# A change to a kernel

A Trainium2 kernel in Tile. Each change is traced through the code before it is run; then its result is given, and at the end why.

## The reference

~~~python
import numpy as np
import jax
import jax.numpy as jnp
def _softmax(x, axis=-1):
    return jax.nn.softmax(x, axis=axis)
def _gelu(x):
    return jax.nn.gelu(x, approximate=True)
def _silu(x):
    return jax.nn.silu(x)
def _sigmoid(x):
    return jax.nn.sigmoid(x)
def _layernorm(x, axis=-1, eps=1e-05):
    m = jnp.mean(x, axis=axis, keepdims=True)
    v = jnp.var(x, axis=axis, keepdims=True)
    return (x - m) / jnp.sqrt(v + eps)
def _scatter_add(tgt, idx, src, axis=0):
    return tgt.at[idx].add(src)
def _segment_sum(src, seg, n):
    return jax.ops.segment_sum(src, seg, n)
kernel_name = 'mk_gnn_ffn_d1_gnn_r8_ff7541'
def setup_inputs(seed: int=0):
    np.random.seed(seed)
    _w = jnp.asarray
    def _rec_inputs():
        import jax
        import jax.numpy as jnp
        _gk = jax.random.key(seed)
        x = -8.776e-05 + 1 * jax.random.normal(jax.random.fold_in(_gk, 1), (1250, 512), jnp.float32)
        _s = jax.random.randint(jax.random.fold_in(_gk, 2), (20000,), 0, 1250, jnp.int32)
        _d = jax.random.randint(jax.random.fold_in(_gk, 3), (20000,), 0, 1250, jnp.int32)
        _loop = jnp.arange(1250, dtype=jnp.int32)
        src = jnp.concatenate([_s, _d, _loop])
        dst = jnp.concatenate([_d, _s, _loop])
        _o = jnp.argsort(dst, stable=True)
        src = src[_o]
        dst = dst[_o]
        return (x, src, dst)
    x, src, dst = _rec_inputs()
    def _L0_gnn_setup():
        import jax, jax.numpy as jnp
        import numpy as np
        N, E, D = (1250, 20000, 512)
        def _graph_conv_max(x, src, dst, W_rel, b, W_root):
            agg = jax.ops.segment_max(x[src], dst, num_segments=N)
            agg = jnp.where(jnp.isfinite(agg), agg, 0.0)
            return agg @ W_rel.T + b + x @ W_root.T
        key = jax.random.key(seed)
        ks = jax.random.split(key, 8)
        x = jax.random.normal(ks[0], (N, D), dtype=jnp.float32)
        edge_index = jax.random.randint(ks[1], (2, E), 0, N, dtype=jnp.int64)
        s = 1.0 / np.sqrt(D)
        W1_rel = jax.random.uniform(ks[2], (D, D), jnp.float32, -s, s)
        b1 = jax.random.uniform(ks[3], (D,), jnp.float32, -s, s)
        W1_root = jax.random.uniform(ks[4], (D, D), jnp.float32, -s, s)
        W2_rel = jax.random.uniform(ks[5], (D, D), jnp.float32, -s, s)
        b2 = jax.random.uniform(ks[6], (D,), jnp.float32, -s, s)
        W2_root = jax.random.uniform(ks[7], (D, D), jnp.float32, -s, s)
        return {'x': x, 'edge_index': edge_index, 'W1_rel': W1_rel, 'b1': b1, 'W1_root': W1_root, 'W2_rel': W2_rel, 'b2': b2, 'W2_root': W2_root}
    _L0_gnn_all = _L0_gnn_setup()
    _L0_gnn_in = {k: v for k, v in _L0_gnn_all.items() if k in ('W1_rel', 'b1', 'W1_root', 'W2_rel', 'b2', 'W2_root')}
    del _L0_gnn_all
    def _L0_ffn_setup():
        import jax, jax.numpy as jnp
        import numpy as np
        B, T, D = (4, 1024, 512)
        E, F, CAP = (8, 256, 512)
        key = jax.random.key(seed)
        ks = jax.random.split(key, 6)
        s = 0.02
        return {'x': jax.random.normal(ks[0], (B, T, D), dtype=jnp.float32), 'Wr': jax.random.normal(ks[1], (D, E), dtype=jnp.float32) * s, 'W1': jax.random.normal(ks[2], (E, D, F), dtype=jnp.float32) * s, 'b1': jax.random.normal(ks[3], (E, F), dtype=jnp.float32) * s, 'W2': jax.random.normal(ks[4], (E, F, D), dtype=jnp.float32) * s, 'b2': jax.random.normal(ks[5], (E, D), dtype=jnp.float32) * s}
    _L0_ffn_all = _L0_ffn_setup()
    _L0_ffn_in = {k: v for k, v in _L0_ffn_all.items() if k in ('Wr', 'W1', 'b1', 'W2', 'b2')}
    del _L0_ffn_all
    return {'x': x, 'src': src, 'dst': dst, 'L0_gnn_W1_rel': _L0_gnn_in['W1_rel'], 'L0_gnn_b1': _L0_gnn_in['b1'], 'L0_gnn_W1_root': _L0_gnn_in['W1_root'], 'L0_gnn_W2_rel': _L0_gnn_in['W2_rel'], 'L0_gnn_b2': _L0_gnn_in['b2'], 'L0_gnn_W2_root': _L0_gnn_in['W2_root'], 'L0_ffn_Wr': _L0_ffn_in['Wr'], 'L0_ffn_W1': _L0_ffn_in['W1'], 'L0_ffn_b1': _L0_ffn_in['b1'], 'L0_ffn_W2': _L0_ffn_in['W2'], 'L0_ffn_b2': _L0_ffn_in['b2']}
def reference(x, src, dst, L0_gnn_W1_rel, L0_gnn_b1, L0_gnn_W1_root, L0_gnn_W2_rel, L0_gnn_b2, L0_gnn_W2_root, L0_ffn_Wr, L0_ffn_W1, L0_ffn_b1, L0_ffn_W2, L0_ffn_b2):
    import jax
    import jax.numpy as jnp
    def _L0_gnn_ref(x, edge_index, W1_rel, b1, W1_root, W2_rel, b2, W2_root):
        import jax, jax.numpy as jnp
        import numpy as np
        N, E, D = (1250, 20000, 512)
        def _graph_conv_max(x, src, dst, W_rel, b, W_root):
            agg = jax.ops.segment_max(x[src], dst, num_segments=N)
            agg = jnp.where(jnp.isfinite(agg), agg, 0.0)
            return agg @ W_rel.T + b + x @ W_root.T
        src, dst = (edge_index[0], edge_index[1])
        h = jax.nn.relu(_graph_conv_max(x, src, dst, W1_rel, b1, W1_root))
        h = jax.nn.relu(_graph_conv_max(h, src, dst, W2_rel, b2, W2_root))
        return h
    def _L0_ffn_ref(x, Wr, W1, b1, W2, b2):
        import jax, jax.numpy as jnp
        import numpy as np
        B, T, D = (4, 1024, 512)
        E, F, CAP = (8, 256, 512)
        Bb, Tt, Dd = x.shape
        N = Bb * Tt
        C = min(CAP, N)
        x_flat = x.reshape(N, Dd)
        logits = x_flat @ Wr
        probs = jax.nn.softmax(logits, axis=0)
        vals, idx = jax.lax.top_k(probs.T, C)
        selected = x_flat[idx]
        h = jax.nn.gelu(jnp.einsum('ecd,edf->ecf', selected, W1) + b1[:, None, :], approximate=False)
        out_e = jnp.einsum('ecf,efd->ecd', h, W2) + b2[:, None, :]
        weighted = vals[..., None] * out_e
        output = jnp.zeros_like(x_flat).at[idx.reshape(-1)].add(weighted.reshape(-1, Dd))
        return output.reshape(Bb, Tt, Dd)
    edge_index = jnp.stack([src, dst])
    x = x + _L0_gnn_ref(_layernorm(x, axis=-1), edge_index, L0_gnn_W1_rel, L0_gnn_b1, L0_gnn_W1_root, L0_gnn_W2_rel, L0_gnn_b2, L0_gnn_W2_root)
    x = x + _L0_ffn_ref(_layernorm(x, axis=-1)[None], L0_ffn_Wr, L0_ffn_W1, L0_ffn_b1, L0_ffn_W2, L0_ffn_b2)[0]
    return x
_drawn_inputs = setup_inputs
def setup_inputs(seed=0):
    import zlib
    import numpy as np
    out = dict(_drawn_inputs(seed))
    spreads = {}
    factors = {'L0_gnn_b1': 6.703,
     'L0_gnn_b2': 3.95,
     'L0_ffn_Wr': 8.0,
     'L0_ffn_W1': 8.0,
     'L0_ffn_b1': 64.0,
     'L0_ffn_W2': 8.0,
     'L0_ffn_b2': 64.0}
    for name, (base, spread) in spreads.items():
        noise = np.random.default_rng([zlib.crc32(name.encode()), seed]).standard_normal(out[name].shape)
        drawn = base * np.exp(spread * noise) if base else spread * noise
        out[name] = jnp.asarray(drawn.astype(out[name].dtype))
    for name, factor in factors.items():
        out[name] = (out[name] * factor).astype(out[name].dtype)
    return out
~~~

## The kernel

This version passes the check below. Parts that the changes do not touch are left out, as marked.

~~~python
from contextlib import ExitStack
import concourse.bass as bass
import concourse.tile as tile
from concourse import mybir
from concourse.bass import ds
from concourse.masks import make_identity
from concourse._compat import with_exitstack
F32 = mybir.dt.float32
I32 = mybir.dt.int32
BF16 = mybir.dt.bfloat16
AF = mybir.ActivationFunctionType
ALU = mybir.AluOpType
AX = mybir.AxisListType
PSUM = bass.MemoryType.PSUM
DRAM = bass.MemoryType.DRAM
P = 128
NEG = -3.0e38
NEGT = -1.0e30
# ... lines 19 to 28 left out
def fast_gnn(tc, ctx, sh, io, y_d):
    nc = tc.nc
    x, src, dst = io["x"], io["src"], io["dst"]
    ident, ones_row, ones_col = sh["ident"], sh["ones_row"], sh["ones_col"]
    TN, NT = sh["TN"], len(sh["rows"])
    N, D = x.shape
    KC = D // P
    LE = src.shape[1]
    NE = P * LE
    EPS = 1e-5
    BN, NB, BR = TN, NT, TN + 1
    C = NB * BR
# ... lines 41 to 46 stand in the diff
    G = 4
    FRW = max(w for w in range(64, 200) if NE % w == 0)
    NF = NE // FRW
    dram = ctx.enter_context(tc.tile_pool(name="fdram", bufs=1, space=DRAM))
    keep = ctx.enter_context(tc.tile_pool(name="fkeep", bufs=1))
    dve, act, pe, pool = (InOrder(tc, e) for e in (nc.vector, nc.scalar, nc.tensor, nc.gpsimd))
    key_d = dram.tile([1, NE + W], F32, name="key_d")
    table_d = [dram.tile([C + 2, D], F32, name=f"table{i}_d") for i in range(2)]
    root_d = [dram.tile([N, D], F32, name=f"root{i}_d") for i in range(2)]
    idx_d = dram.tile([NT, NR * TN], BF16, name="idx_d")
    rest_d = dram.tile([N, W], F32, name="rest_d")
    late_d = dram.tile([N, D], F32, name="ovf_d")
    acc = keep.tile([P, NT, D], F32, name="acc")
    ohs = keep.tile([P, NT, NR * TN], BF16, name="ohs")
    yT = ohs.rearrange("p t n -> p (t n)")[:, :2 * KC * N].bitcast(F32).rearrange("p (c n) -> p c n", c=KC)
    flag_i = keep.tile([1, 1], I32, name="flag_i")
    gctx = ctx.enter_context(ExitStack())
    gw = gctx.enter_context(tc.tile_pool(name="gw", bufs=1))
    gk = gctx.enter_context(tc.tile_pool(name="gwork", bufs=2))
    hp = gctx.enter_context(tc.tile_pool(name="hist", bufs=4))
    small = gctx.enter_context(tc.tile_pool(name="small", bufs=3))
    ps_t = gctx.enter_context(tc.tile_pool(name="ps_t", bufs=2, space=PSUM))
    ps_m = gctx.enter_context(tc.tile_pool(name="ps_m", bufs=2, space=PSUM))
    ps_q = gctx.enter_context(tc.tile_pool(name="ps_q", bufs=2, space=PSUM))
# ... lines 71 to 73 left out
    with nc.allow_non_contiguous_dma(reason="first of every row"):
        nc.sync.dma_start(fr_i, dst_q[:, 0:1].rearrange("q o -> o q"))
    scratch = hp.tile([P, G * D], F32, name="hb")
# ... lines 77 to 82 left out
    x_t = x.rearrange("(t p) d -> p t d", p=TN)
    for k, (t0, t1) in enumerate(((0, 3), (3, 6), (6, NT))):
        for p0, p1 in SPLIT:
# ... lines 86 to 91 stand in the diff
    q_i = gw.tile([P, NT], I32, name="q_i")
    first_i = gw.tile([P, NT], I32, name="first_i")
    slot_i = gw.tile([P, NT], I32, name="slot_i")
    nat_i = gw.tile([P, NT, K0], I32, name="nat_i")
    for whole in (q_i, first_i, slot_i, nat_i):
        pool.memset(whole, 0)
    iota_w = gw.tile([P, W], F32, name="iota_w")
    pool.iota(iota_w, pattern=[[1, W]], base=0, channel_multiplier=0,
              allow_small_or_imprecise_dtypes=True)
    bins = iota_w[:, :NBIN]
# ... lines 102 to 104 left out
    top_c = gw.tile([P, NB, R], F32, name="top_c")
    pool.iota(top_c, pattern=[[-BR, NB], [0, R]], base=C, channel_multiplier=0,
              allow_small_or_imprecise_dtypes=True)
# ... lines 108 to 118 stand in the diff
    pool.memset(last, 0.0)
    pool.memset(last[:, TN - 1:TN], 1.0)
    ones_b = gw.tile([P, TN], BF16, name="ones_b")
# ... lines 122 to 125 left out
                       pattern=[[1, TN]], channel_multiplier=-1)
    lim = gw.tile([P, NBIN], F32, name="lim")
# ... lines 128 to 155 stand in the diff
    fr_f = gw.tile([1, NF], F32, name="fr_f")
    dve.tensor_copy(fr_f, fr_i)
    pfr = ps_m.tile([P, D], F32, name="pm")
    pe.matmul(pfr[:TN, :NF], ones_row[:, :TN], fr_f, start=True, stop=True)
    dve.tensor_single_scalar(b_i, s_i, 1049, op=ALU.mult)
    dve.tensor_single_scalar(b_i, b_i, 17, op=ALU.logical_shift_right)
    dve.tensor_tensor(key, s_i, b_i, op=ALU.add)
    dve.tensor_scalar(key, key, -1.0, float(C), op0=ALU.mult, op1=ALU.add)
# ... lines 164 to 171 left out
    found = hp.tile([P, G * D], F32, name="hb").bitcast(I32)[:, :NT * FRW].rearrange(
# ... lines 173 to 183 left out
    dve.tensor_tensor(bad[:, 1:2], df[:, 0:1], plf, op=ALU.is_lt)
    nreal = gw.tile([P, 1], F32, name="nreal")
# ... lines 186 to 191 stand in the diff
        dve.bn_aggr(mvs[:TN, t, :], st[:TN])
    def spread(t0, t1):
        dve.tensor_scalar_add(rstd[:TN, t0:t1], mvs[:TN, t0:t1, 1], EPS)
# ... lines 195 to 203 stand in the diff
            pe.transpose(pt[:, c, :TN], rows[:, c * P:(c + 1) * P], ident[:TN, :TN])
# ... lines 205 to 217 stand in the diff
    def counted(t):
# ... lines 219 to 241 stand in the diff
        wins.append(win)
    pnx = ps_m.tile([P, D], F32, name="pm")
# ... lines 244 to 254 stand in the diff
    dve.tensor_scalar(pad[:TN], deg[:TN], 0.5, float(C), op0=ALU.is_lt, op1=ALU.add)
# ... lines 256 to 266 stand in the diff
        dve.scalar_tensor_tensor(keys[:TN], iota_w[:TN], deg[:TN, t:t + 1], wins[t][:TN],
                                 op0=ALU.is_lt, op1=ALU.mult)
        top = gk.tile([P, NB, 8], F32, name="top")
        for b in range(NB):
            cand = keys
            if b:
                cand = gk.tile([P, W], F32, name="cand")
                dve.scalar_tensor_tensor(cand[:TN], keys[:TN], float(C - BR * b), keys[:TN],
                                         op0=ALU.is_le, op1=ALU.mult)
            dve.max(top[:TN, b, :], cand[:TN])
        sel = gk.tile([P, NR], F32, name="sel")
        dve.tensor_max(sel[:TN].rearrange("p (b r) -> p b r", r=R), top[:TN, :, :R], none_c[:TN])
        loc = gk.tile([P, NR], F32, name="loc")
        dve.tensor_sub(loc[:TN], top_c[:TN].rearrange("p b r -> p (b r)"), sel[:TN])
        pt = ps_t.tile([P, KC, P], F32, name="pt")
        pe.transpose(pt[:NR, 0, :TN], loc[:TN], ident[:TN, :TN])
        lt = gk.tile([P, TN], BF16, name="lt")
        act.copy(lt[:NR, :], pt[:NR, 0, :TN])
        nc.sync.dma_start(idx_d[t:t + 1, :].rearrange("o (k n) -> (o k) n", n=TN), lt[:NR, :])
        nc.sync.dma_start(ohs[:BR, t, :], idx_d[t:t + 1, :].to_broadcast([BR, NR * TN]))
        cur = keys
        for k in list(range(0, NR - 8, 8)) + [NR - 8]:
            new = gk.tile([P, W], F32, name="new")
# ... lines 290 to 292 left out
        ov = gk.tile([P, 8], F32, name="ov")
        dve.max(ov[:TN], cur[:TN])
        dve.tensor_scalar(nat_i[:TN, t, :], ov[:TN, :K0], -1.0, pad[:TN, t:t + 1],
                          op0=ALU.mult, op1=ALU.add)
        dve.memset(ov[:, K0:], -1.0)
        dve.match_replace(out=rest[:TN, t, :], in_to_replace=ov[:TN], in_values=cur[:TN],
                          imm_value=0.0)
        dve.tensor_scalar(junk[:TN, :W], rest[:TN, t, :], 0.5, None, op0=ALU.is_gt, op1=ALU.add,
                          accum_out=left[:TN, t:t + 1])
# ... lines 302 to 350 stand in the diff
                      left[:TN].unsqueeze(2).to_broadcast([TN, NT, NBIN]), op=ALU.is_equal)
    cum = gw.tile([P, NT + 1, NBIN], BF16, name="cum")
# ... lines 353 to 358 stand in the diff
    nbt = NT * NBIN
    pe.matmul(pos[:TN, :nbt], lower_b[:TN, :], ohc[:TN].rearrange("p t k -> p (t k)"),
# ... lines 361 to 363 left out
    tot = gw.tile([P, NBIN], F32, name="tot")
    dve.tensor_copy(tot[:TN], ptot[:TN, :NBIN])
# ... lines 366 to 372 stand in the diff
    slot = gw.tile([P, NT], F32, name="slot")
    dve.reduce_sum(slot[:TN], at[:TN], axis=AX.X)
    dve.tensor_copy(slot_i[:TN], slot[:TN])
    puts = []
    for t in range(NT):
        put = pool.indirect_dma_start(
            out=rest_d[:, :], out_offset=bass.IndirectOffsetOnAxis(ap=slot_i[:TN, t:t + 1], axis=0),
            in_=rest[:TN, t, :], in_offset=None)
# ... lines 381 to 396 stand in the diff
        nk = -(-CAPS[i] // 8)
        ov = gk.tile([P, nk * 8], F32, name=f"lov{nk}")
        for k in range(nk):
            dve.max(ov[:TN, k * 8:k * 8 + 8], cur[:TN])
            if k + 1 < nk:
                new = gk.tile([P, W], F32, name="lnew")
                dve.match_replace(out=new[:TN], in_to_replace=ov[:TN, k * 8:k * 8 + 8],
                                  in_values=cur[:TN], imm_value=0.0)
                cur = new
# ... lines 406 to 544 stand in the diff
    nc = tc.nc
    x, src, dst = io["x"], io["src"], io["dst"]
    ident, ones_row, ones_col = sh["ident"], sh["ones_row"], sh["ones_col"]
    TN, rows = sh["TN"], sh["rows"]
    NT = len(rows)
    N, D = x.shape
    KC = D // P
    NP = NT * P
    LE = src.shape[1]
    NE = P * LE
    EPS = 1e-5
    G = 4
    keep = ctx.enter_context(tc.tile_pool(name="keep", bufs=1))
    dram = ctx.enter_context(tc.tile_pool(name="dram", bufs=1, space=DRAM))
    xs = keep.tile([P, NT, D], F32, name="xs")
    yT = keep.tile([P, KC, N], F32, name="yT")
    gctx = ctx.enter_context(ExitStack())
    keep = gctx.enter_context(tc.tile_pool(name="wkeep", bufs=1))
# ... lines 563 to 587 left out
    with tc.tile_pool(name="srt", bufs=1) as sp, tc.tile_pool(name="srt2", bufs=2) as sp2, \
            tc.tile_pool(name="srt_ps", bufs=1, space=PSUM) as pp:
# ... lines 590 to 622 left out
        pieces = [(c0, min(512, NP - c0)) for c0 in range(0, NP, 512)]
        dst_c = dst.rearrange("p j -> (p j)").rearrange("(c p) -> c p", p=P)
        src_c = src.rearrange("p j -> (p j)").rearrange("(c p) -> c p", p=P)
        def onehot(i):
# ... lines 627 to 630 left out
            oh = sp2.tile([P, NP], F32, name="oh")
# ... lines 632 to 638 left out
        with tc.For_i(0, n_trips, 1) as i:
            dc, oh = onehot(i)
# ... lines 641 to 644 left out
        with tc.For_i(0, n_trips, 1) as i:
            sc = sp2.tile([P, 1], I32, name="sc")
            nc.scalar.dma_start(sc, src_c[ds(i, 1), :].rearrange("o p -> p o"))
            dc, oh = onehot(i)
            tot = columns(oh, ones, "tot")
            ear = columns(oh, lower, "ear")
            at = sp2.tile([P, NP], F32, name="at")
# ... lines 652 to 663 left out
    with tc.tile_pool(name="seg", bufs=1) as sp, tc.tile_pool(name="seg2", bufs=2) as sp2, \
# ... lines 665 to 706 left out
        for t in range(NT):
# ... lines 708 to 711 left out
            row = sp2.tile([P, LE], F32, name="row")
# ... lines 713 to 722 left out
    ps_m = gctx.enter_context(tc.tile_pool(name="gps_m", bufs=3, space=PSUM))
    def normalized(t, dest):
        r = rows[t]
        st = small.tile([P, 6], F32, name="st")
# ... lines 727 to 742 left out
        weights = []
        for i, (rel, b, root) in enumerate(((io["w1_rel_t"], io["b1"], io["w1_root_t"]), (io["w2_rel_t"], io["b2"], io["w2_root_t"]))):
# ... lines 745 to 752 left out
        def root_part(layer, t):
            wroot, brow, _ = weights[layer]
            r = rows[t]
            pm = ps_m.tile([P, D], F32, name="pm")
            for c in range(KC):
                nc.tensor.matmul(pm[:r], yT[:, c, t * P:t * P + r], wroot[:, c, :],
                                 start=(c == 0), stop=False)
            nc.tensor.matmul(pm[:r], ones_row[:, :r], brow, start=False, stop=True)
            nc.scalar.copy(rootp[:r, t, :], pm[:r])
# ... lines 762 to 766 left out
                hb = hp.tile([P, G, D], F32, name="hb")
# ... lines 768 to 800 left out
        def conv(layer, t):
            flat = hist_d[layer].rearrange("p j d -> (p j) d")
            r = rows[t]
            ag = gk.tile([P, D], F32, name="ag", bufs=3)
            nc.gpsimd.indirect_dma_start(
                out=ag[:, :], out_offset=None, in_=flat,
                in_offset=bass.IndirectOffsetOnAxis(ap=end_i[:, t:t + 1], axis=0))
            nc.vector.tensor_scalar_mul(ag, ag, has[:, t:t + 1])
            agT = gk.tile([P, KC, P], F32, name="agT")
            transposed(t, ag, agT[:, :, :r])
            pm = ps_m.tile([P, D], F32, name="pm")
            for c in range(KC):
                nc.tensor.matmul(pm[:r], agT[:, c, :r], weights[layer][2][:, c, :],
                                 start=(c == 0), stop=(c == KC - 1))
            hs = gk.tile([P, D], F32, name="hs", bufs=3)
            nc.vector.tensor_add(hs[:r], pm[:r], rootp[:r, t, :])
            return hs
# ... lines 818 to 847 left out
def expert_choice(tc, ctx, sh, xs, yT, y_d, out):
    nc = tc.nc
    ident, node_tile, rows = sh["ident"], sh["TN"], sh["rows"]
    wr, fw1, fb1_t, fw2, fb2 = sh["wr"], sh["fw1"], sh["fb1_t"], sh["fw2"], sh["fb2"]
    E, D, F = fw1.shape
    N = out.shape[0]
    KC = D // P
    FC = F // P
    TN = node_tile
    NT = len(rows)
    CAP = min(512, N)
    R = P // E
# ... lines 860 to 867 left out
    ps_m = ctx.enter_context(tc.tile_pool(name="fps_m", bufs=3, space=PSUM))
# ... lines 869 to 884 left out
    for i, shift in enumerate((26, 22, 18, 14, 10, 6, 2, 0)):
# ... lines 886 to 903 left out
        pl = ps_m.tile([P, D], F32, name="pm")
# ... lines 905 to 920 left out
    def by_token(of, into, only=None):
# ... lines 922 to 938 left out
    rest = rp.tile([P, NT, E], F32, name="rest")
# ... lines 940 to 947 left out
    for i, shift in enumerate((26, 22, 18, 14, 10, 6, 2, 0)):
# ... lines 949 to 980 left out
        po = ps_m.tile([P, D], F32, name="pm")
# ... lines 982 to 984 left out
    at = rp.tile([P, NT, E], F32, name="at")
# ... lines 986 to 1002 left out
    def listed(e):
        pi = ps_x.tile([P, CC * 5], F32, name="pi")
        for t in range(NT):
            oh = rp2.tile([P, P], BF16, name="oh", bufs=4)
# ... lines 1007 to 1011 left out
        idx = rp2.tile([P, CC], I32, name="idx", bufs=3)
# ... lines 1013 to 1025 left out
    def expert(e, idx, val, ysel):
# ... lines 1027 to 1036 left out
        hT = rp2.tile([P, FC, CAP], F32, name="hT")
        for f in range(FC):
            ph = ps_m.tile([P, D], F32, name="pm")
# ... lines 1040 to 1042 left out
            nc.scalar.activation(hT[:, f, :], ph[:, :CAP], AF.Gelu,
                                 bias=fb1_s[:, e * FC + f:e * FC + f + 1])
        for c in range(CC):
            po = ps_m.tile([P, D], F32, name="pm")
# ... lines 1047 to 1088 left out
):
    nc = tc.nc
    N, D = x.shape
    io = {"x": x, "src": src, "dst": dst, "w1_rel_t": w1_rel_t, "b1": b1, "w1_root_t": w1_root_t,
          "w2_rel_t": w2_rel_t, "b2": b2, "w2_root_t": w2_root_t}
    const = ctx.enter_context(tc.tile_pool(name="const", bufs=1))
    dram = ctx.enter_context(tc.tile_pool(name="ydram", bufs=1, space=DRAM))
    y_d = [dram.tile([N, D], F32, name=f"y{i}_d") for i in range(2)]
    ident = const.tile([P, P], F32, name="ident")
    make_identity(nc, ident)
    ones_row = const.tile([1, P], F32, name="ones_row")
    nc.vector.memset(ones_row, 1.0)
    ones_col = const.tile([P, 1], F32, name="ones_col")
    nc.vector.memset(ones_col, 1.0)
    sh = {"ident": ident, "ones_row": ones_row, "ones_col": ones_col,
          "wr": wr, "fw1": fw1, "fb1_t": fb1_t, "fw2": fw2, "fb2": fb2}
    TN = 125
    assert N % TN == 0
    fast = dict(TN=TN, rows=[TN] * (N // TN))
    wide = dict(TN=P, rows=[min(P, N - t * P) for t in range((N + P - 1) // P)])
    flags = const.tile([1, 1], I32, name="flags")
    with ExitStack() as st:
# ... lines 1111 to 1121 stand in the diff
    from concourse.bass_utils import run_bass_kernel_spmd as run
    a = {k: np.asarray(v) for k, v in inputs.items()}
    n, d = a["x"].shape
    n_edges = a["src"].shape[0]
# ... lines 1126 to 1131 left out
    e, f = a["L0_ffn_b1"].shape
    given = {
# ... lines 1134 to 1136 left out
        "w1_rel_t": flipped(a["L0_gnn_W1_rel"]),
# ... lines 1138 to 1150 left out
    for name, v in given.items():
        v = np.ascontiguousarray(v)
        arrays[f"in_{name}"] = v
        args.append(nc.dram_tensor(f"in_{name}", v.shape, mybir.dt.from_np(v.dtype), kind="ExternalInput").ap())
    args.append(nc.dram_tensor("out_0", (n, d), F32, kind="ExternalOutput").ap())
# ... lines 1156 to 1159 left out
~~~

## The check

Each version is built for the chip and then run in the instruction-level simulator with its race detector on. The run must end, and the outputs must be finite and agree with the reference within bounds. A version can fail by a data race, a semaphore race, a deadlock, NaN or inf, wrong values, a read of memory that it has not written, or a refusal by the build. The simulator fills memory that was never written with NaN and refuses most reads of bytes that still belong to an earlier tile. Tile gives a tile its slot at its first write; tiles of one tag take their slots in the order in which the code first writes them, while other ready work may be reordered; a deadlock over slots is found when the kernel is built.

## Change 1, to the kernel above

~~~diff
--- before.py
+++ after.py
@@ -41,6 +41,7 @@
     R = 2
     NR = NB * R
     K0 = 7
+    LINES = 8
     CAPS = (34, 15, 12, 11, 9, 8, 7, 5, 4, 2)
     W = 64
     NBIN = 40
@@ -86,6 +87,16 @@
             (nc.scalar if k % 2 else nc.sync).dma_start(acc[p0:p1, t0:t1, :], x_t[p0:p1, t0:t1, :])
     with nc.allow_non_contiguous_dma(reason="one column"):
         nc.scalar.dma_start(pl_i[1:P, :], dst[0:P - 1, LE - 1:LE])
+    lent = gw.tile([P, KC * D], F32, name="wrel", bufs=1)
+    taken = [0]
+    def borrowed(*shape):
+        size = 1
+        for n in shape:
+            size *= n
+        assert taken[0] + size <= KC * D
+        part = lent[:, taken[0]:taken[0] + size]
+        taken[0] += size
+        return part.rearrange("p (a b) -> p a b", b=shape[1]) if len(shape) > 1 else part
     node = gw.tile([P, NT], F32, name="node")
     pool.iota(node, pattern=[[TN, NT]], base=0, channel_multiplier=1,
               allow_small_or_imprecise_dtypes=True)
@@ -108,11 +119,11 @@
     none_c = gw.tile([P, NB, R], F32, name="none_c")
     pool.iota(none_c, pattern=[[-BR, NB], [0, R]], base=C - BN, channel_multiplier=0,
               allow_small_or_imprecise_dtypes=True)
-    after = gw.tile([P, TN], F32, name="after")
+    after = borrowed(TN)
     pool.memset(after, 1.0)
     pool.affine_select(out=after, in_=after, compare_op=ALU.is_equal, fill=0.0, base=-1,
                        pattern=[[-1, TN]], channel_multiplier=1)
-    wrap = gw.tile([P, TN], F32, name="wrap")
+    wrap = borrowed(TN)
     pool.memset(wrap, 0.0)
     pool.memset(wrap[0:1, TN - 1:TN], 1.0)
     last = gw.tile([P, TN], F32, name="last")
@@ -128,28 +139,35 @@
     pool.memset(lim, 1.0e9)
     for i in range(NT - 1, -1, -1):
         pool.memset(lim[:, CAPS[i]:CAPS[i] + 1], float(i * TN))
-    negrow = gk.tile([P, D], F32, name="line", bufs=9)[0:1, :]
+    negrow = gk.tile([P, D], F32, name="line", bufs=LINES)[0:1, :]
     pool.memset(negrow, NEGT)
-    zerorow = gk.tile([P, D], F32, name="line", bufs=9)[0:1, :]
+    zerorow = gk.tile([P, D], F32, name="line", bufs=LINES)[0:1, :]
     pool.memset(zerorow, 0.0)
-    xb = gw.tile([P, NT, D], F32, name="xb")
+    xh = gw.tile([P, NT, 3, D], BF16, name="xh")
+    negh = gk.tile([P, D], F32, name="line", bufs=LINES)[0:1, :].bitcast(BF16)
+    pool.memset(negh[:, :D], NEGT)
+    pool.memset(negh[:, D:], 0.0)
     nc.sync.dma_start(key_d[:, NE:], zerorow[:, :W])
-    nc.sync.dma_start(xb[BN:BR, :, :], negrow[:, :].unsqueeze(1).to_broadcast([1, NT, D]))
+    for k in range(3):
+        part = negh[:, :D] if k == 0 else negh[:, D:]
+        nc.sync.dma_start(xh[BN:BR, :, k, :], part.unsqueeze(1).to_broadcast([1, NT, D]))
     for tab in table_d:
         nc.sync.dma_start(tab[:C, :].rearrange("(b r) d -> r b d", r=BR)[BN:BR],
                           negrow[:, :].unsqueeze(1).to_broadcast([1, NT, D]))
         nc.sync.dma_start(tab[C:C + 1, :], negrow)
         nc.sync.dma_start(tab[C + 1:C + 2, :], zerorow)
-    weights = []
-    def load_weights(rel, b, root):
+    weights = [[None] * 3, [None] * 3]
+    def load_root(layer):
         wroot = gw.tile([P, KC, D], F32, name="wroot", bufs=1)
-        nc.sync.dma_start(wroot, root.rearrange("(c p) n -> p c n", p=P))
+        nc.sync.dma_start(wroot, io[f"w{layer + 1}_root_t"].rearrange("(c p) n -> p c n", p=P))
         brow = gw.tile([1, D], F32, name="brow", bufs=1)
-        nc.sync.dma_start(brow, b)
+        nc.sync.dma_start(brow, io[f"b{layer + 1}"])
+        weights[layer][:2] = wroot, brow
+    def load_rel(layer):
         wrel = gw.tile([P, KC, D], F32, name="wrel", bufs=1)
-        nc.sync.dma_start(wrel, rel.rearrange("(c p) n -> p c n", p=P))
-        weights.append((wroot, brow, wrel))
-    load_weights(io["w1_rel_t"], io["b1"], io["w1_root_t"])
+        nc.sync.dma_start(wrel, io[f"w{layer + 1}_rel_t"].rearrange("(c p) n -> p c n", p=P))
+        weights[layer][2] = wrel
+    load_root(0)
     def stored(dest, rows):
         for p0, p1 in SPLIT:
             nc.sync.dma_start(dest[p0:p1, :], rows[p0:p1])
@@ -186,6 +204,7 @@
     dve.tensor_scalar(jle, df, float(N) - 0.5, None, op0=ALU.is_lt, op1=ALU.add, accum_out=nreal)
     mvs = gw.tile([P, NT, 2], F32, name="mvs")
     rstd = gw.tile([P, NT], F32, name="rstd")
+    shift = gw.tile([P, NT], F32, name="shift")
     def moments(t):
         st = small.tile([P, 6], F32, name="st")
         dve.bn_stats(st[:TN], acc[:TN, t, :])
@@ -195,9 +214,22 @@
         act.activation(rstd[:TN, t0:t1], rstd[:TN, t0:t1], AF.Sqrt)
     def inverted(t0, t1):
         dve.reciprocal(rstd[:TN, t0:t1], rstd[:TN, t0:t1])
-    def normed(t, dest):
-        dve.tensor_scalar(dest, acc[:TN, t, :], mvs[:TN, t, 0:1], rstd[:TN, t:t + 1],
-                          op0=ALU.subtract, op1=ALU.mult)
+        dve.scalar_tensor_tensor(shift[:TN, t0:t1], mvs[:TN, t0:t1, 0], -1.0, rstd[:TN, t0:t1],
+                                 op0=ALU.mult, op1=ALU.mult)
+    def normed(t):
+        yn = gk.tile([P, D], F32, name="line", bufs=LINES)
+        act.activation(yn[:TN], acc[:TN, t, :], AF.Identity, bias=shift[:TN, t:t + 1],
+                       scale=rstd[:TN, t:t + 1])
+        return yn
+    def parts(t, row, sub):
+        act.copy(xh[:TN, t, 0, :], row[:TN])
+        yield
+        r1 = gk.tile([P, D], F32, name="line", bufs=LINES)
+        sub(r1[:TN], row[:TN], xh[:TN, t, 0, :])
+        act.copy(xh[:TN, t, 1, :], r1[:TN])
+        yield
+        sub(xh[:TN, t, 2, :], r1[:TN], xh[:TN, t, 1, :])
+        yield
     def turned(rows, dest):
         pt = ps_t.tile([P, KC, P], F32, name="pt")
         for c in range(KC):
@@ -205,13 +237,18 @@
         act.copy(dest, pt[:, :, :TN])
     def root_part(layer, t):
         wr, br, _ = weights[layer]
+        row = gk.tile([P, D], F32, name="line", bufs=LINES)
+        nc.sync.dma_start(row[:TN], table_d[layer][t * BR:t * BR + TN, :])
         hT = gk.tile([P, KC, TN], F32, name="turn", bufs=3)
-        turned(xb[:TN, t, :], hT)
+        turned(row[:TN], hT)
+        yield
         pm = ps_m.tile([P, D], F32, name="pm")
+        pe.matmul(pm[:TN], ones_row[:, :TN], br, start=True, stop=False)
+        yield
         for c in range(KC):
-            pe.matmul(pm[:TN], hT[:, c, :], wr[:, c, :], start=(c == 0), stop=False)
-        pe.matmul(pm[:TN], ones_row[:, :TN], br, start=False, stop=True)
-        rt = gk.tile([P, D], F32, name="line", bufs=9)
+            pe.matmul(pm[:TN], hT[:, c, :], wr[:, c, :], start=False, stop=(c == KC - 1))
+            yield
+        rt = gk.tile([P, D], F32, name="line", bufs=LINES)
         act.copy(rt[:TN], pm[:TN])
         nc.sync.dma_start(root_d[layer][t * TN:(t + 1) * TN, :], rt[:TN])
     cnt = gw.tile([P, NT], F32, name="cnt")
@@ -219,23 +256,28 @@
         dve.tensor_scalar(junk[:TN, :FRW], found[:TN, t, :], node[:TN, t:t + 1], None, op0=ALU.is_lt,
                           op1=ALU.add, accum_out=cnt[:TN, t:t + 1])
     half = NT // 2
+    split = {}
+    def begin_row(t):
+        row = normed(t)
+        stored(table_d[0][t * BR:t * BR + BN, :], row)
+        split[t] = parts(t, row, pool.tensor_sub)
+        next(split[t])
     for t in range(half):
         moments(t)
     spread(0, half)
-    for t in range(3):
-        counted(t)
     inverted(0, half)
-    for t in range(half):
-        normed(t, xb[:TN, t, :])
-        stored(table_d[0][t * BR:t * BR + BN, :], xb[:BN, t, :])
-    for t in range(3, NT):
+    for t in range(half, NT):
+        moments(t)
+    spread(half, NT)
+    inverted(half, NT)
+    for t in range(NT):
         counted(t)
     first = gw.tile([P, NT], F32, name="first")
     dve.scalar_tensor_tensor(first[:TN], q_f[:TN], float(FRW), cnt[:TN], op0=ALU.mult, op1=ALU.add)
     dve.tensor_copy(first_i[:TN], first[:TN])
     wins = []
     for t in range(NT):
-        win = gw.tile([P, W], F32, name=f"win{t}")
+        win = borrowed(W)
         pool.indirect_dma_start(
             out=win[:, :], out_offset=None, in_=key_d[:, :],
             in_offset=bass.IndirectOffsetOnAxis(ap=first_i[:, t:t + 1], axis=1))
@@ -244,11 +286,6 @@
     pe.matmul(pnx[:TN, :NT], after[:TN, :], first[:TN, :], start=True, stop=False)
     pe.matmul(pnx[:TN, :NT - 1], wrap[:TN, :], first[:TN, 1:NT], start=False, stop=False)
     pe.matmul(pnx[:TN, NT - 1:NT], last, nreal, start=False, stop=True)
-    for t in range(half):
-        root_part(0, t)
-    for t in range(half, NT):
-        moments(t)
-    spread(half, NT)
     deg = gw.tile([P, NT], F32, name="deg")
     dve.tensor_sub(deg[:TN], pnx[:TN, :NT], first[:TN])
     pad = gw.tile([P, NT], F32, name="pad")
@@ -256,11 +293,7 @@
     over = gw.tile([P, NT], F32, name="over")
     dve.tensor_single_scalar(over[:TN], deg[:TN], W + 0.5, op=ALU.is_gt)
     dve.reduce_sum(bad[:TN, 2:3], over[:TN], axis=AX.X)
-    inverted(half, NT)
-    for t in range(half, NT):
-        normed(t, xb[:TN, t, :])
-        stored(table_d[0][t * BR:t * BR + BN, :], xb[:BN, t, :])
-    rest = gw.tile([P, NT, W], F32, name="rest")
+    rest = borrowed(NT, W)
     left = gw.tile([P, NT], F32, name="left")
     def listed(t):
         keys = gk.tile([P, W], F32, name="keys")
@@ -302,49 +335,57 @@
     def onehots(t):
         ob = ohs[:BR, t, :]
         dve.tensor_scalar(ob, ob, iota_p[:BR], None, op0=ALU.is_equal)
-        pair = ob.rearrange("p (b r n) -> p b r n", r=R, n=TN)
-        dve.tensor_sub(pair[:, :, 1, :], pair[:, :, 1, :], pair[:, :, 0, :])
     def gathers(rows):
         hb = hp.tile([P, G * D], F32, name="hb").rearrange("p (g d) -> p g d", g=G)
-        for k, (table, idx) in enumerate(rows):
+        for k, (table, *idx) in enumerate(rows):
+            table, idx = (table, idx[0]) if len(idx) == 1 else (table_d[table], late_i[idx[0]][:, idx[1]:idx[1] + 1])
             pool.indirect_dma_start(
                 out=hb[:, k, :], out_offset=None, in_=table[:, :],
                 in_offset=bass.IndirectOffsetOnAxis(ap=idx, axis=0))
         return hb, len(rows)
-    def merged(hb_g, into, fresh):
+    def wide():
+        return gk.tile([P, 2, D], F32, name="wide", bufs=2)
+    def merged(hb_g, aw, fresh):
         hb, g = hb_g
+        if g == 4 and fresh:
+            dve.tensor_max(aw[:TN], hb[:TN, 0:2, :], hb[:TN, 2:4, :])
+            return
+        assert not fresh
         if g == 4:
             dve.tensor_max(hb[:TN, 0:2, :], hb[:TN, 0:2, :], hb[:TN, 2:4, :])
         if g == 3:
             dve.tensor_max(hb[:TN, 0, :], hb[:TN, 0, :], hb[:TN, 2, :])
-        if fresh and g == 1:
-            dve.tensor_copy(into, hb[:TN, 0, :])
-        elif fresh:
-            dve.tensor_max(into, hb[:TN, 0, :], hb[:TN, 1, :])
+        if g == 1:
+            dve.tensor_max(aw[:TN, 0, :], aw[:TN, 0, :], hb[:TN, 0, :])
         else:
-            if g > 1:
-                dve.tensor_max(hb[:TN, 0, :], hb[:TN, 0, :], hb[:TN, 1, :])
-            dve.tensor_max(into, into, hb[:TN, 0, :])
+            dve.tensor_max(aw[:TN], aw[:TN], hb[:TN, 0:2, :])
+    def folded(aw, into):
+        dve.tensor_max(into, aw[:TN, 0, :], aw[:TN, 1, :])
     def grouped(rows):
         return [rows[j:j + G] for j in range(0, len(rows), G)]
     def own(layer, t):
         return [(table_d[layer], nat_i[:, t, k:k + 1]) for k in range(K0)]
     def back(t):
         return [(late_d, slot_i[:, t:t + 1])]
-    EARLY = 4
+    EARLY = 6
+    KEPT = 2
     early = []
     for t in range(NT):
+        begin_row(t)
+        if t:
+            next(split[t - 1])
         listed(t)
-        if t < NT - half:
-            root_part(0, half + t)
-        if t < EARLY:
-            early.append([gathers(rows) for rows in grouped(own(0, t))])
-        if t in (5, 6):
-            onehots(t - 5)
-        if t in (6, 8):
-            e = (t - 6) // 2
-            for k, hb_g in enumerate(early[e]):
-                merged(hb_g, acc[:TN, e, :], k == 0)
+        if t:
+            next(split[t - 1])
+    for _ in range(2):
+        next(split[NT - 1])
+    for t in range(KEPT):
+        early.append([gathers(rows) for rows in grouped(own(0, t))])
+    def own_early(t, fetched):
+        aw = wide()
+        for k, hb_g in enumerate(fetched):
+            merged(hb_g, aw, k == 0)
+        folded(aw, acc[:TN, t, :])
     dve.tensor_scalar_min(left[:TN], left[:TN], float(NBIN - 1))
     ohc = gw.tile([P, NT, NBIN], BF16, name="ohc")
     dve.tensor_tensor(ohc[:TN], bins[:TN].unsqueeze(1).to_broadcast([TN, NT, NBIN]),
@@ -353,6 +394,7 @@
     dve.memset(cum[:, 0, :], 0.0)
     for t in range(NT):
         dve.tensor_add(cum[:TN, t + 1, :], cum[:TN, t, :], ohc[:TN, t, :])
+    onehots(0)
     ptot = ps_m.tile([P, D], F32, name="pm")
     pe.matmul(ptot[:TN, :NBIN], ones_b[:TN, :], cum[:TN, NT, :], start=True, stop=True)
     pos = ps_m.tile([P, D], F32, name="pm")
@@ -366,7 +408,7 @@
     more = gw.tile([P, NBIN], F32, name="more")
     dve.tensor_tensor_scan(more[:TN], tot[:TN], tot[:TN], 0.0, op0=ALU.add, op1=ALU.max)
     dve.tensor_scalar(more[:TN], more[:TN], -1.0, float(N), op0=ALU.mult, op1=ALU.add)
-    at = gw.tile([P, NT, NBIN], F32, name="at")
+    at = borrowed(NT, NBIN)
     dve.tensor_tensor(at[:TN], pos[:TN, :nbt].rearrange("p (t k) -> p t k", k=NBIN),
                       more[:TN].unsqueeze(1).to_broadcast([TN, NT, NBIN]), op=ALU.add)
     dve.tensor_mul(at[:TN], at[:TN], ohc[:TN])
@@ -381,16 +423,16 @@
         for other in puts:
             tc.declare_no_dep(put.ins, other, reason="distinct rows")
         puts.append(put.ins)
-    for e in range(2, EARLY):
-        for k, hb_g in enumerate(early[e]):
-            merged(hb_g, acc[:TN, e, :], k == 0)
+    for t in range(KEPT):
+        own_early(t, early[t])
+    onehots(1)
     dve.tensor_tensor(tot[:TN], more[:TN], lim[:TN], op=ALU.is_gt)
     dve.reduce_sum(bad[:TN, 3:4], tot[:TN], axis=AX.X)
     bads = gw.tile([P, 1], F32, name="bads")
     dve.tensor_add(bads, bad[:, 0:1], bad[:, 1:2])
     for k in (2, 3):
         dve.tensor_add(bads[:TN], bads[:TN], bad[:TN, k:k + 1])
-    late_i = []
+    late_i = {}
     def late_list(i):
         cur = gk.tile([P, W], F32, name="late")
         nc.sync.dma_start(cur[:TN], rest_d[i * TN:(i + 1) * TN, :])
@@ -406,139 +448,168 @@
         li = gw.tile([P, nk * 8], I32, name=f"late_i{i}")
         dve.memset(li[96:P], 0)
         dve.tensor_scalar(li[:TN], ov[:TN], -1.0, float(C), op0=ALU.mult, op1=ALU.add)
-        late_i.append(li)
+        late_i[i] = li
     def block_steps(with_own):
-        work = [(t, b) for t in range(NT) for b in range(NB)]
-        ups, pqs, ohf = {}, {}, None
-        def begun(t, b):
-            nonlocal ohf
-            if b % 2 == 0:
-                ohf = gk.tile([P, 2 * R, TN], F32, name="ohf", bufs=3)
-                act.copy(ohf[:BR].rearrange("p k n -> p (k n)"),
-                         ohs[:BR, t, b * R * TN:(b + 2) * R * TN])
-            pd = ps_m.tile([P, D], F32, name="pm")
-            pe.matmul(pd[:TN], ohf[:BR, (b % 2) * R + 1, :], xb[:BR, b, :], start=True, stop=True)
-            up = gk.tile([P, D], F32, name="up", bufs=3)
-            act.activation(up[:TN], pd[:TN], AF.Relu)
-            ups[t, b] = (up, ohf)
-        def ended(t, b):
-            up, oh = ups.pop((t, b))
-            if b % 2 == 0:
-                pqs[t] = ps_q.tile([P, 2, D], F32, name="pq")
-            pq = pqs[t]
-            pe.matmul(pq[:TN, b % 2, :], oh[:BR, (b % 2) * R, :], xb[:BR, b, :], start=True, stop=False)
-            pe.matmul(pq[:TN, b % 2, :], ident[:TN, :TN], up[:TN], start=False, stop=True)
-            return pq
-        begun(*work[0])
-        for n, (t, b) in enumerate(work):
-            if n + 1 < len(work):
-                begun(*work[n + 1])
-            pq = ended(t, b)
-            if b % 2 == 0:
+        for t in range(NT):
+            for b in range(NB):
+                pq = ps_q.tile([P, R, D], F32, name="pq")
+                for r in range(R):
+                    oh = ohs[:BR, t, (b * R + r) * TN:(b * R + r + 1) * TN]
+                    for k in range(3):
+                        pe.matmul(pq[:TN, r, :], oh, xh[:BR, b, k, :], start=(k == 0), stop=(k == 2))
+                yield
+                if b == 0:
+                    acc2 = gk.tile([P, R, D], F32, name="acc2", bufs=2)
+                    act.copy(acc2[:TN], pq[:TN])
+                else:
+                    dve.tensor_max(acc2[:TN], acc2[:TN], pq[:TN])
+                if b == NB - 1:
+                    if t in with_own:
+                        folded(acc2, acc2[:TN, 0, :])
+                        dve.tensor_max(acc[:TN, t, :], acc[:TN, t, :], acc2[:TN, 0, :])
+                    else:
+                        folded(acc2, acc[:TN, t, :])
+                yield
+    def in_turn(pieces):
+        for piece in pieces:
+            yield from piece
+    def first_phase(layer, lead, groups, lists):
+        blocks = block_steps(set(range(EARLY)))
+        roots = in_turn([root_part(layer, t) for t in range(NT)])
+        n_steps, done = NT * NB, 0
+        for n, (rows, i, fresh, whole) in enumerate(groups):
+            due = lead + (n_steps - lead) * n // len(groups)
+            if i is not None and fresh:
+                for k in (i, i + 1):
+                    if k < NT and k not in lists:
+                        late_list(k)
+                        lists.add(k)
+            hb_g = gathers(rows)
+            while done < due:
+                if layer == 0 and done % NB == 4 and done // NB + 2 < NT:
+                    onehots(done // NB + 2)
+                next(blocks)
+                next(roots, None)
+                next(blocks)
+                done += 1
+            if fresh:
+                aw = wide()
+            if len(rows) < 4 and fresh:
+                dve.tensor_max(aw[:TN, 0, :], hb_g[0][:TN, 0, :], hb_g[0][:TN, 1, :])
+                assert len(rows) == 2
+                whole(aw, False)
                 continue
-            if b == 1:
-                acc2 = gk.tile([P, 2, D], F32, name="acc2", bufs=1)
-                act.copy(acc2[:TN], pq[:TN])
-            else:
-                dve.tensor_max(acc2[:TN], acc2[:TN], pq[:TN])
-            if b == NB - 1:
-                if t in with_own:
-                    dve.tensor_max(acc2[:TN, 0, :], acc2[:TN, 0, :], acc2[:TN, 1, :])
-                    dve.tensor_max(acc[:TN, t, :], acc[:TN, t, :], acc2[:TN, 0, :])
-                else:
-                    dve.tensor_max(acc[:TN, t, :], acc2[:TN, 0, :], acc2[:TN, 1, :])
-            yield
-    def conv(layer, t, rl, xt, finish):
+            merged(hb_g, aw, fresh)
+            if whole:
+                whole(aw, True)
+        while done < n_steps:
+            next(blocks)
+            next(roots, None)
+            next(blocks)
+            done += 1
+        for _ in roots:
+            pass
+    def own_groups(layer, tiles):
+        groups = []
+        for t in tiles:
+            parts_ = grouped(own(layer, t))
+            for k, rows in enumerate(parts_):
+                whole = (lambda aw, both, t=t: folded(aw, acc[:TN, t, :])) if k + 1 == len(parts_) else None
+                groups.append((rows, None, k == 0, whole))
+        return groups
+    def late_groups(layer):
+        groups = []
+        def kept(aw, both, i):
+            if both:
+                folded(aw, aw[:TN, 0, :])
+            stored(late_d[i * TN:(i + 1) * TN, :], aw[:, 0, :])
+        for i in range(NT):
+            parts_ = [[(layer, i, k) for k in range(CAPS[i])][j:j + G] for j in range(0, CAPS[i], G)]
+            for k, rows in enumerate(parts_):
+                whole = (lambda aw, both, i=i: kept(aw, both, i)) if k + 1 == len(parts_) else None
+                groups.append((rows, i, k == 0, whole))
+        return groups
+    def conv(layer, t):
         agT = gk.tile([P, KC, TN], F32, name="turn", bufs=3)
         turned(acc[:TN, t, :], agT)
+        rl = gk.tile([P, D], F32, name="line", bufs=LINES)
+        nc.sync.dma_start(rl[:TN], root_d[layer][t * TN:(t + 1) * TN, :])
         pm = ps_m.tile([P, D], F32, name="pm")
         pe.matmul(pm[:TN], ident[:TN, :TN], rl[:TN], start=True, stop=False)
         for c in range(KC):
             pe.matmul(pm[:TN], agT[:, c, :], weights[layer][2][:, c, :], start=False, stop=(c == KC - 1))
-        finish(t, pm, xt)
-    def aggregate(layer, blocks, done, groups, finish, beside):
-        for n, (rows, into, fresh, store) in enumerate(groups):
-            hb_g = gathers(rows)
-            due = (n + 1) * NT * NB // 2 // len(groups)
-            while done < due:
-                next(blocks)
-                done += 1
-            if n % 3 == 2 and beside:
-                beside.pop(0)()
-            if into is None:
-                if fresh:
-                    ao = gk.tile([P, D], F32, name="line", bufs=9)
-                merged(hb_g, ao[:TN], fresh)
-                if store is not None:
-                    stored(store, ao)
-            else:
-                merged(hb_g, into, fresh)
-        while beside:
-            beside.pop(0)()
-        order = list(range(EARLY, NT))
-        for t in range(EARLY):
-            order.insert(2 * t + 1, t)
-        waiting = None
-        for t in order:
-            rl = gk.tile([P, D], F32, name="line", bufs=9)
-            nc.sync.dma_start(rl[:TN], root_d[layer][t * TN:(t + 1) * TN, :])
-            xt = None
-            if layer == 1:
-                xt = gk.tile([P, D], F32, name="line", bufs=9)
-                nc.sync.dma_start(xt[:TN], x[t * TN:(t + 1) * TN, :])
-            fetched = [gathers(rows) for rows in grouped((own(layer, t) if t >= EARLY else []) + back(t))]
-            if waiting:
-                conv(layer, *waiting, finish)
-            for hb_g in fetched:
-                merged(hb_g, acc[:TN, t, :], False)
-            waiting = (t, rl, xt)
-        conv(layer, *waiting, finish)
-    def early_groups(layer):
-        return [(rows, acc[:TN, t, :], k == 0, None)
-                for t in range(EARLY) for k, rows in enumerate(grouped(own(layer, t)))]
-    def late_groups(layer):
-        groups = []
-        for i in range(NT):
-            parts = grouped([(table_d[layer], late_i[i][:, k:k + 1]) for k in range(CAPS[i])])
-            for k, rows in enumerate(parts):
-                store = late_d[i * TN:(i + 1) * TN, :] if k + 1 == len(parts) else None
-                groups.append((rows, None, k == 0, store))
-        return groups
-    def hidden(t, pm, xt):
-        act.activation(xb[:TN, t, :], pm[:TN], AF.Relu)
-        stored(table_d[1][t * BR:t * BR + BN, :], xb[:BN, t, :])
-    unfinished = []
-    def residual(t, pm, xt):
-        finished()
+        return pm
+    def hidden(t):
+        pm = conv(0, t)
+        row = gk.tile([P, D], F32, name="line", bufs=LINES)
+        act.activation(row[:TN], pm[:TN], AF.Relu)
+        stored(table_d[1][t * BR:t * BR + BN, :], row)
+        yield from parts(t, row, dve.tensor_sub)
+    def residual(t):
+        xt = gk.tile([P, D], F32, name="line", bufs=LINES)
+        nc.sync.dma_start(xt[:TN], x[t * TN:(t + 1) * TN, :])
+        pm = conv(1, t)
+        yield
         dve.scalar_tensor_tensor(acc[:TN, t, :], pm[:TN], 0.0, xt[:TN], op0=ALU.max, op1=ALU.add)
         moments(t)
         spread(t, t + 1)
-        unfinished.append(t)
-    def finished():
-        while unfinished:
-            t = unfinished.pop()
-            inverted(t, t + 1)
-            yn = gk.tile([P, D], F32, name="line", bufs=9)
-            normed(t, yn[:TN])
-            stored(y_d[t * TN:(t + 1) * TN, :], yn)
-            turned(yn[:TN], yT[:, :, t * TN:(t + 1) * TN])
-    for t in range(2, 4):
-        onehots(t)
-    blocks = block_steps(set(range(EARLY)))
-    AHEAD = 4
-    for _ in range(AHEAD):
-        next(blocks)
-    for i in range(NT):
-        late_list(i)
+        yield
+        inverted(t, t + 1)
+        yn = normed(t)
+        stored(y_d[t * TN:(t + 1) * TN, :], yn)
+        turned(yn[:TN], yT[:, :, t * TN:(t + 1) * TN])
+        yield
+    def second_phase(layer, finish):
+        going = []
+        def on():
+            for g in list(going):
+                if next(g, True):
+                    going.remove(g)
+        def own_rest(t):
+            aw = wide()
+            for k, rows in enumerate(grouped(own(layer, t))):
+                merged(gathers(rows), aw, k == 0)
+            folded(aw, aw[:TN, 0, :])
+            dve.tensor_max(acc[:TN, t, :], acc[:TN, t, :], aw[:TN, 0, :])
+        def backs(tiles):
+            hb, _ = gathers([(late_d, slot_i[:, t:t + 1]) for t in tiles])
+            for k, t in enumerate(tiles):
+                dve.tensor_max(acc[:TN, t, :], acc[:TN, t, :], hb[:TN, k, :])
+        def ended(t):
+            on()
+            g = finish(t)
+            next(g)
+            going.append(g)
+        order = list(range(EARLY, NT))
+        own_rest(order[0])
+        backs((0, 1, 2, 3))
+        for t in (0, 1):
+            ended(t)
+        own_rest(order[1])
+        for t in (2, 3):
+            ended(t)
+        backs((4, 5, 6, 7))
+        for t in (4, 5):
+            ended(t)
+        own_rest(order[2])
+        for t in (6, 7):
+            ended(t)
+        own_rest(order[3])
+        backs((8, 9))
+        for t in (8, 9):
+            ended(t)
+        while going:
+            on()
     pbad = ps_m.tile([P, D], F32, name="pm")
     pe.matmul(pbad[:1, :1], bads, ones_col, start=True, stop=True)
     dve.tensor_scalar(flag_i, pbad[:1, :1], 1.0, None, op0=ALU.min)
-    aggregate(0, blocks, AHEAD, late_groups(0), hidden,
-              [lambda t=t: onehots(t) for t in range(4, NT)])
-    load_weights(io["w2_rel_t"], io["b2"], io["w2_root_t"])
-    aggregate(1, block_steps(set(range(EARLY))), 0, early_groups(1) + late_groups(1), residual,
-              [lambda t=t: root_part(1, t) for t in range(NT)])
-    finished()
+    load_rel(0)
+    first_phase(0, 6, late_groups(0) + own_groups(0, range(KEPT, EARLY)), set())
+    load_root(1)
+    second_phase(0, hidden)
+    load_rel(1)
+    first_phase(1, 12, late_groups(1) + own_groups(1, range(EARLY)), set(range(NT)))
+    second_phase(1, residual)
     gctx.close()
     return acc, yT, flag_i
 def general_gnn(tc, ctx, sh, io, y_d):
@@ -1111,11 +1182,6 @@
         xs, yT, flag_i = fast_gnn(tc, st, {**sh, **fast}, io, y_d[0])
         nc.vector.tensor_copy(flags, flag_i)
         expert_choice(tc, st, {**sh, **fast}, xs, yT, y_d[0], out)
-    n_again = nc.values_load(flags[0:1, 0:1], min_val=0, max_val=1)
-    with tc.For_i(0, n_again, 1):
-        with ExitStack() as st:
-            xs, yT = general_gnn(tc, st, {**sh, **wide}, io, y_d[1])
-            expert_choice(tc, st, {**sh, **wide}, xs, yT, y_d[1], out)
 def kernel(**inputs):
     import numpy as np
     import concourse.bacc as bacc
~~~

### Trace

**Step 1. Hunks in order.**
- `LINES = 8`: tag "line" goes from 9 to 8 slots.
- `lent`, tag "wrel", [P, 2048] F32. `borrowed()` carves `after`, `wrap`, the wins, `rest` and `at` out of it.
- `xb` F32 becomes `xh` [P, 10, 3, 512] BF16. `negh` fills its row 125.
- `load_weights` splits into `load_root` and `load_rel`.
- `shift`, `normed` on ScalarE, `parts`, and `root_part` as a generator reading `table_d`.
- `begin_row`, with moments and counts moved.
- `onehots` loses its subtraction. `merged` now works on a `wide` pair, and `folded` is new.
- `EARLY = 6`, `KEPT = 2`; only tiles 0 and 1 are gathered early.
- `late_i` becomes a dict.
- `block_steps` uses three BF16 matmuls per r. `first_phase`, `own_groups`, `second_phase` and the final call order are new, and `late_groups` is rewritten.
- The fallback `For_i` is removed.

**Step 2. Borrowed memory.** Sizes are 125 + 125 + 10·64 + 10·64 + 10·40 = 1930, at most 2048, so the assert holds. Does anything read a borrowed part after `load_rel(0)` takes the one slot? `late_list` reads `rest_d`, which is DRAM. `after` and `wrap` end at `pnx`, `at` ends at `slot`, and `rest` ends at the puts. All these stand before `load_rel(0)`, so the release waits only on earlier work.

**Step 3. Space.** Growth: xh +10240, acc2 +4096, wide +8192, shift +40. Shrinkage: line −2048, up −6144, ohf −6000, borrowed parts −7720. The net is about +656 bytes. The full total depends on lines left out, so no sum is formed.

**Step 4. BF16 split and the matmuls.** Both operands are BF16, and each `pq[:TN, r, :]` is 512 fp32, one bank. Each r has its own group, start at k=0 and stop at k=2. The PSUM page of the Trainium skill says that the first matmul of a group clears the bits of its whole bank; the two r groups use different banks, so neither disturbs the other. Row 125 comes from `xh[BN:BR, :, k, :]` for all three k, rows 0..124 from `parts`, whose three pieces cover an fp32 mantissa. An empty choice selects row 125, about −1e30, finite. `dve.tensor_max(acc2, acc2, pq)` has one PSUM input. PSUM use is 4 + 2 + 2 banks, all 8.

**Step 5. Are all generator steps taken?** `begin_row(t)` performs the first part. `next(split[t-1])` twice performs the other two, and the loop after finishes tile 9. `GpSimd` subtracts only SBUF tensors there, which is legal. Row 125 and rows 0..124 are therefore present before the first block.

**Step 6. Slots of "line".** row_t is allocated, then r1_{t-1}, then row_{t+1}, and then row_t has its last read. At most two tiles of the tag come in between, against 8 slots. In `second_phase`, each `ended` adds rl, a row or xt, and one r1, and `on()` retires the previous one. In `residual`, `pm` spans one yield and is read by `on()` before the next conv takes a slot. No cycle appears. Tag "hb": four early tiles in four slots, consumed by `own_early` before the next gather.

**Step 7. Group shapes.** Late groups per i are 9, 4, 3, 3, 3, 2, 2, 2, 1, 1, which makes 30. The fresh group always has 4 rows, save i=9 with 2, which takes the short branch and calls `kept(aw, False)`. Own groups are 4 + 3. `assert not fresh` is not hit. `late_list(0)` and `(1)` precede the first gather, so `late_i` holds its keys.

**Step 8. One-hots.** `onehots(0)` and `(1)` come first. At done = 4, 14, ..., 74 come `onehots(2)` to `(9)`. Block tile 2 starts at done = 20, so each is ready. The last `due` in layer 0 is 6 + 94·37//38 = 97, which passes 74.

**Step 9. Who owns `acc[:TN, t, :]`?** For t in 0..5, `with_own` makes the block's last step do `dve.tensor_max(acc[:TN, t, :], acc[:TN, t, :], acc2[:TN, 0, :])`. That presumes the own rows already stand in acc. Tiles 0 and 1 of layer 0 satisfy this through `own_early`. What of tiles 2..5? Their own rows come from `own_groups(0, range(KEPT, EARLY))`, placed after the 30 late groups, so n = 30..37 of 38.

First trip: n = 0, due 6. Middle: tile 2's blocks end at done = 30; at n = 10, due = 6 + 940//38 = 30. At that moment acc tile 2 still holds the raw x loaded at the start, and it becomes max(x, blocks). At n = 31, due = 6 + 2914//38 = 82, and then `whole` runs `folded(aw, acc[:TN, t, :])`, which is `dve.tensor_max(into, aw[:TN, 0, :], aw[:TN, 1, :])`. This does not read `into`; it overwrites it. Tiles 3, 4 and 5 had their blocks done at 40, 50 and 60, while their overwrites come at n = 33, 35, 37, with due 87, 92, 97.

**Step 10. Is the loss repaired later?** `second_phase` for tiles 0..5 adds only `backs`, the late rows. `own_rest` runs for tiles 6..9 alone. The one-hot choices are up to 20 neighbours per node (two per bucket, ten buckets), and the natural and late lists take only what is left: `cur` goes through the match-replace chain over `NR` before `ov`. So most of about 33 neighbours vanish from the maximum for nodes 250..749.

**Step 11. Layer 1.** The groups are `late_groups(1) + own_groups(1, range(EARLY))`, 42 of them. Tile 0's second own group is n = 31, due = 12 + 88·31//42 = 76, while its blocks ended at done = 10. All of tiles 0..5 lose their block maxima. The removed form put `early_groups(1)` in front.

**Step 12. Race or NaN?** Both writes to acc are VectorE instructions in program order on tracked bytes, so there is no race. All the data is finite.

**Step 13. Remaining places.** `load_root(1)` follows the end of roots 0, and `load_rel(1)` follows the last conv of layer 0. The fallback's removal matters only when the flag is 1; nothing printed shows that for these inputs. yT aliases ohs, but is written in `residual` after the last block read.

**Step 14. Weighing.** The overwrite is certain on every schedule. The maximum over about 13 instead of about 33 normal values shifts the aggregate by several tenths per feature in six of ten tiles, and the top-k choice of tokens shifts too. A build refusal over space stays a small possibility. The forecast is finite but wrong output.

Verdict before the run: it gives wrong values (chance of passing: 4 in 100).

### Result

The version gave wrong values.

~~~text
output 0 (1250, 512): relative error 1.152e-01 (under 2e-2 is asked for); farthest at (785, 244): 7.91993522644043 for 10.07514762878418
~~~

## Trying a fix

Steps 9 and 11 found this fault. Losing block maxima in tiles 0 to 5 corrupts aggregates; layer 1 and token choice can carry that to row 785, tile 6: 7.9199 against 10.0751, relative error 1.152e-01. Late own rows must be merged into `acc`, after blocks initialise it.

~~~diff
--- before.py
+++ after.py
@@ -475,5 +475,5 @@
             yield from piece
     def first_phase(layer, lead, groups, lists):
-        blocks = block_steps(set(range(EARLY)))
+        blocks = block_steps(set(range(KEPT)) if layer == 0 else set())
         roots = in_turn([root_part(layer, t) for t in range(NT)])
         n_steps, done = NT * NB, 0
@@ -511,9 +511,12 @@
             pass
     def own_groups(layer, tiles):
+        def joined(aw, t):
+            folded(aw, aw[:TN, 0, :])
+            dve.tensor_max(acc[:TN, t, :], acc[:TN, t, :], aw[:TN, 0, :])
         groups = []
         for t in tiles:
             parts_ = grouped(own(layer, t))
             for k, rows in enumerate(parts_):
-                whole = (lambda aw, both, t=t: folded(aw, acc[:TN, t, :])) if k + 1 == len(parts_) else None
+                whole = (lambda aw, both, t=t: joined(aw, t)) if k + 1 == len(parts_) else None
                 groups.append((rows, None, k == 0, whole))
         return groups
~~~

Only layer 0 tiles 0 and 1 hold own rows beforehand. Elsewhere blocks overwrite `acc` first: tile 5 ends at done = 60, while layer 0 merges start at 82 and layer 1 merges at 76. Old x and layer 0 aggregates therefore drop out. No tile is added, only one maximum per delayed own list. The main risk is a second value error hidden by this one, perhaps in left-out lines; a pass remains likely. Chance of passing: 88 in 100.

The patched version passed the check.

The pass confirms that blocks may overwrite `acc` where own rows come later, and that merging those rows by a maximum afterwards gives the right result. It cures the fault, with no gather moved; the patched version was not run on a chip. Neither hunk was tested alone. The removed fallback `For_i` stays removed: when the flag is 1 nothing recomputes the output, and the check does not show that path sound.

## Why change 1 failed

The deciding rule comes from the code: a value written before a plain overwrite is lost, so within one layer's maximum only the first producer of an `acc` tile may write it without reading it. Before the change, tiles 0 to 3 of layer 0 were filled from `early` before the blocks began, and `early_groups(1)` stood in front for layer 1, so each of these own parts preceded its block maximum. The writes are VectorE writes in the code's own order, so a chip would compute the same wrong maximum (not run).

The trace in hindsight. The forecast was right. Steps 9 and 11 decided it, and their dues 30, 82, 87, 92, 97 and 76 recount correctly.

Step 6 is false in "`on()` retires the previous one": `on()` advances each generator by one piece, and both `hidden` and `residual` yield three times, so a tile leaves `going` only on the third `on()`. Its "one r1" is false for `residual`, which takes `xt`, `rl` and later `yn`.

Step 14's "six of ten tiles" holds for layer 1 only; layer 0 overwrites four, tiles 2 to 5.

Step 3 leaves the full space total open; the failing run reached output, which settles that it fitted. Step 13's doubt about the flag's value stays open: the patched version passed without the fallback, but no message prints the flag.

To carry over. When accumulation into a shared buffer is reordered, list for each tile and layer which producer writes first, and check that only that one overwrites and every later one reads the buffer.
